# A change to a kernel

A Trainium2 kernel in raw Bass. Each change is traced through the code before it is run; then its result is given, and at the end why.

## The inputs

From the reference program:

~~~python
kernel_name = 'mk_gnn_resnorm_d1_gnn_r32_0fb87e'
~~~

The reference program's inputs, by name, type and shape:

~~~text
x: float32 [3125, 64]
src: int32 [103125]
dst: int32 [103125]
L0_gnn_l0_Wl: float32 [64, 256]
L0_gnn_l0_bl: float32 [256]
L0_gnn_l0_Wr: float32 [64, 256]
L0_gnn_l0_br: float32 [256]
L0_gnn_l0_att: float32 [4, 64]
L0_gnn_l0_bias: float32 [256]
L0_gnn_l1_Wl: float32 [256, 256]
L0_gnn_l1_bl: float32 [256]
L0_gnn_l1_Wr: float32 [256, 256]
L0_gnn_l1_br: float32 [256]
L0_gnn_l1_att: float32 [4, 64]
L0_gnn_l1_bias: float32 [256]
L0_gnn_l2_Wl: float32 [256, 256]
L0_gnn_l2_bl: float32 [256]
L0_gnn_l2_Wr: float32 [256, 256]
L0_gnn_l2_br: float32 [256]
L0_gnn_l2_att: float32 [4, 64]
L0_gnn_l2_bias: float32 [256]
L0_gnn_l3_Wl: float32 [256, 64]
L0_gnn_l3_bl: float32 [64]
L0_gnn_l3_Wr: float32 [256, 64]
L0_gnn_l3_br: float32 [64]
L0_gnn_l3_att: float32 [1, 64]
L0_gnn_l3_bias: float32 [64]
L0_gnn_ln_w: float32 [64]
L0_gnn_ln_b: float32 [64]
~~~

## The kernel

This version passes the check below. Parts that the changes do not touch are left out, as marked.

~~~python
from contextlib import ExitStack
import concourse.bass as bass
from concourse import mybir
F32 = mybir.dt.float32
BF16 = mybir.dt.bfloat16
I32 = mybir.dt.int32
U8 = mybir.dt.uint8
ALU = mybir.AluOpType
ACT = mybir.ActivationFunctionType
AX = mybir.AxisListType
P = 128
CT = 32
GT = 4
NG = CT // GT
HMAX = 4
LAG = NG + 5
PACE = 2 * CT + 1
BIG = 2.0 ** 100
SLOPE_ATT = 0.2
SLOPE_OUT = 0.01
EPS = 1e-5
PARTS = 3
MG = 13
MS = 7
SV = 20
SP_ = 3
SA = 4
DST0 = 2
SRC0 = 10
TURN0 = 13
LIST0 = 15
def ceil_div(a, b):
    return -(-a // b)
def lin(c, a, b):
    i, k = c
    return a * k + b if i is None else i * (2 * a) + (a * k + b)
def shift(c, d):
    return (c[0], c[1] + d)
def program(nc, x, src, dst, layers, ln_w, ln_b, out):
    N, F = x.shape
    E = src.shape[0]
    NB = ceil_div(N, P)
    OT = ceil_div(E, P)
    NC = ceil_div(OT + NB - 1, CT)
    NC += NC % 2
    NT = NC * CT
    TG = ceil_div(NT, P)
    NL = len(layers)
    HS = [lay["att"].shape[0] for lay in layers]
    FS = [h * F for h in HS]
    FP = [max(f, P) for f in FS]
    WR = [FP[l] + HMAX for l in range(NL)]
    WS = [FS[l] + 2 * HS[l] for l in range(NL)]
    KI = [F] + FS[:-1]
    KC = [ceil_div(k, P) for k in KI]
    KP = [min(k, P) for k in KI]
    WROW, WSUM, FMAX = max(WR), max(WS), max(FS)
    AREA = NB * WROW
    EDIV = max(d for d in range(1, P + 1) if E % d == 0)
    EROW = E // EDIV
    LASTN = N - (NB - 1) * P
    NPAD = (OT + 1) * P - E
    W_DMAS = [0]
    for l in range(NL):
        W_DMAS.append(W_DMAS[-1] + 16 * (2 * KC[l] + HS[l]))
    W_DMAS = W_DMAS[1:]
    V_DMAS = 16 * 3
    NK = [f // P for f in FP]
    UNITS_BEFORE = [sum(NC * NG * NK[m] for m in range(l)) for l in range(NL)]
    STARTS = [NB * q // MG for q in range(MG + 1)]
    SELF = [NB * q // MS for q in range(MS + 1)]
    group_of = [q for q in range(MG) for _ in range(STARTS[q], STARTS[q + 1])]
    with ExitStack() as ctx:
        def sb(name, shape, dt=F32):
            return ctx.enter_context(nc.sbuf_tensor(name, shape, dt))
        def sem(name):
            return ctx.enter_context(nc.semaphore(name))
        def dram(name, shape, dt=F32):
            return nc.dram_tensor(name, shape, dt, kind="Internal").ap()
# ... lines 80 to 85 left out
        ring = sb("ring", [P, 2 * CT * WROW])
# ... lines 87 to 89 left out
        ident = sb("ident", [P, P])
        iota_row = sb("iota_row", [P, P])
        iota_col = sb("iota_col", [P, 1])
# ... lines 93 to 132 left out
        bias_out = sb("bias_out", [P, FMAX])
        att_hi = sb("att_hi", [P, FMAX])
        att_lo = sb("att_lo", [P, FMAX])
        att_cols = sb("att_cols", [P, 2, 2 * CT - HMAX])
        node_mask = sb("node_mask", [P, NB])
        bias_part = sb("bias_part", [PARTS, 2, 2 * FMAX], BF16)
        bias_rows = sb("bias_rows", [PARTS, 2 * FMAX], BF16)
        ones_rows = sb("ones_rows", [PARTS, P], BF16)
        lnw = sb("lnw", [P, 2, F])
        tiny = sb("tiny", [P, 8])
        ps_z = ctx.enter_context(nc.psum_tensor("ps_z", [P, 3, 512], F32))
        ps_p = ctx.enter_context(nc.psum_tensor("ps_p", [P, 512], F32))
        ps_s = ctx.enter_context(nc.psum_tensor("ps_s", [P, 512], F32))
        ps_m = ctx.enter_context(nc.psum_tensor("ps_m", [P, 512], F32))
        ps_o = ctx.enter_context(nc.psum_tensor("ps_o", [P, 2, 512], F32))
        WIN = NC * (P + 2)
        SPARE = 2 * AREA + P
        assert SPARE + 4 * FMAX + 8 * NB * HMAX + 2 * (NT + 1) <= 2 * CT * WROW and AREA + NB * P + WIN <= SPARE
        spare = ring[:, SPARE:]
        weights = spare[:, 0:4 * FMAX].rearrange("p (k f) -> p k f", k=2)
        small = spare[:, 4 * FMAX:4 * FMAX + 8 * NB * HMAX].rearrange("p (k n) -> p k n", k=8)
        pads = weighted[0:1, 0, :, :].rearrange("o t f -> o (t f)")[:, 0:2 * NPAD].bitcast(I32).rearrange("o (k e) -> o k e", k=2)
        tmp = relu_z[:, :, :, :, :].rearrange("p a t k e -> p (a t k e)").rearrange("p (k f) -> p k f", f=FMAX)
        assert AREA + 4 * FMAX <= CT * WR[0] and max(WR) == WR[0] and (NC - 1) % 2 == 1
        bias_in, bias_rest = (ring[0:PARTS, AREA + k * 2 * FMAX:AREA + (k + 1) * 2 * FMAX] for k in range(2))
        PM_L, PM_F, PM_C, PM_B = P, 2 * P, 3 * P, 3 * P + 2
        PP_PROB, PP_MAX, PP_IOTA, PP_MERGE = 0, P, 2 * P, 3 * P
# ... lines 160 to 163 left out
        dve_own = sem("dve_own")
        counts_ready = sem("counts_ready")
        counts_sum = sem("counts_sum")
        runs_ready = sem("runs_ready")
        rows_in = sem("rows_in")
        keys_ready = sem("keys_ready")
# ... lines 170 to 180 left out
        lists_ready = sem("lists_ready")
        pens_copied = sem("pens_copied")
        pens_ready = sem("pens_ready")
        x_room = sem("x_room")
        x_in = sem("x_in")
        att_room = sem("att_room")
        vectors_in = sem("vectors_in")
        weights_in = sem("weights_in")
        att_ready = sem("att_ready")
        bias_ready = sem("bias_ready")
        h_ready = sem("h_ready")
        turned = sem("turned")
        turned_out = sem("turned_out")
        projected = sem("projected")
        parted = sem("parted")
        second = sem("second")
# ... lines 197 to 241 left out
        def area(which, width):
            o = which * AREA
            return ring[:, o:o + NB * width].rearrange("p (b f) -> p b f", b=NB)
        def turned_in(l):
            return ring[:, AREA:AREA + KC[l] * NB * P].rearrange("p (k n) -> p k n", k=KC[l])
        x_place = acc[:, :, 0:F]
        def layer_in(l, b, k):
            return x_place[:, b, :] if l == 0 else area(0, WR[l - 1])[:, b, k * P:k * P + KP[l]]
        def halves(n):
            return [(q, q * P, min((q + 1) * P, n)) for q in range(ceil_div(n, P))]
        def rest_of(b, n):
            return tmp[:, 2 + b % 6, 0:n]
        def bank(b):
            return (ps_o[:, 0, :], ps_o[:, 1, :], ps_s[:, :], ps_m[:, :])[b % 4]
        before_pens = pen_b[:, :, :].rearrange("p c e -> p (c e)").bitcast(F32)
        def prep(o, n, dt=F32):
            v = before_pens[:, o:o + n]
            return v if dt == F32 else v.bitcast(dt)
        TP = TG * P
# ... lines 261 to 290 left out
        def rows(l, x2, t, n):
            s = (x2 * CT + t) * WR[l]
            return ring[:, s:s + n * WR[l]].rearrange("p (t w) -> p t w", t=n)
        def slots(c, old, new):
            def due(g):
                if g < LAG - NG:
                    return (shift(c, -2), g + 2 * NG - LAG) if old else None
                return (shift(c, -1), g + NG - LAG) if new else None
            return [(g, due(g - 1), due(g), due(g + 1)) for g in range(NG)]
        DRAIN = LAG - 1
        def late(l, c, g):
            n = (c[1] - (l + 1) * NC) * NG + g + DRAIN
            return n if n >= 0 else None
        def edge_phase(eng, l, run):
            b = l * NC
            for c, scores, softmax, old, new in ((b, True, False, False, False), (b + 1, True, True, False, True)):
                run((None, c), scores, softmax, slots((None, c), old, new))
            for k in range(2, NC):
                run((None, b + k), True, True, slots((None, b + k), True, True))
            for c, scores, softmax, old, new in ((b + NC, False, True, True, True), (b + NC + 1, False, False, True, False)):
                run((None, c), scores, softmax, slots((None, c), old, new))
        def blocks_of(eng, l, c, t, n):
            _, v = nc.values_load_multi_w_load_instructions(
                block_row[0:1, bass.ds(local(l, c, CT, t + 1), n)], engines={eng.engine}, min_val=0, max_val=NB - 1,
                skip_runtime_bounds_check_because="a count of block ends not after the tile, of NB - 1 in all")
            return v
        def blocks_of_group(eng, l, c, g):
            _, v = nc.values_load_multi_w_load_instructions(
                block_bytes.bitcast(I32)[0:1, bass.ds(local(l, c, NG, g), 1)], engines={eng.engine}, min_val=0,
                max_val=(NB - 1) * 0x01010101,
                skip_runtime_bounds_check_because="four counts of block ends, one per byte, of NB - 1 in all")
            return [(v[0] >> 24 if k == GT - 1 else (v[0] >> 8 * k) & 255 if k else v[0] & 255)
                    .with_bounds(min_val=0, max_val=NB - 1) for k in range(GT)]
        def y_root(q):
            return tiny[:, 6:7] if q == 0 else small[:, 4, 0:NB]
        def par(c):
            return c[1] % 2
        def unit(l, c, g, j):
            return UNITS_BEFORE[l] + ((c[1] - l * NC) * NG + g) * NK[l] + j
        def local(l, c, a, b):
            return lin(shift(c, -l * NC), a, b)
        def at_least(eng, s, value):
            if not isinstance(value, int) or value > 0:
                eng.wait_ge(s, value)
        def broadcast(v, n=P):
            return v.rearrange("(o f) -> o f", o=1).partition_broadcast(n)[:, 0, :]
        @block.sync
        def _(sp):
# ... lines 339 to 353 left out
            def load_vectors(l):
                lay = layers[l]
                for q, name in enumerate(("bl", "br")):
                    sp.dma_start(bias_in[:, q * FS[l]:(q + 1) * FS[l]], broadcast(lay[name], PARTS)).then_inc(vectors_in, 16)
                sp.dma_start(att_hi[:, 0:FS[l]], broadcast(lay["att"].rearrange("h f -> (h f)"))).then_inc(vectors_in, 16)
            def load_weights(l):
                lay = layers[l]
# ... lines 361 to 371 left out
            def local_destinations(l, c, j):
                at_least(sp, oht_ready, lin(c, NG // 2, j - 1))
                sp.dma_start(locbc[:, j % 2, :],
                             loc_d[bass.ds(local(l, c, CT, j * 2 * GT), 2 * GT), :]
                             .rearrange("t e -> (t e)").rearrange("(o f) -> o f", o=1).partition_broadcast(P)[:, 0, :]
                             ).then_inc(loc_in[j % 2], 16)
# ... lines 378 to 403 left out
            for l in range(NL):
                if l > 0:
                    load_weights(l)
                for q in range(MG):
                    b0, b1 = STARTS[q], STARTS[q + 1]
                    sp.wait_ge(q_taken, l * NB + b1)
                    sp.dma_start(table[l][b0 * P:b1 * P, :].rearrange("(b p) f -> p b f", p=P),
                                 area(0, WR[l])[:, b0:b1, :]).then_inc(table_out, 16)
                sp.dma_start(bias_out[:, 0:FS[l]], broadcast(layers[l]["bias"])).then_inc(bias_ready, 16)
                if l == 0:
                    local_destinations(0, (None, 0), 0)
# ... lines 415 to 435 left out
        def _(pool):
            n = [0]
            def link(ins):
                n[0] += 1
                ins.then_inc(pool_own, 1)
                pool.wait_ge(pool_own, n[0])
# ... lines 442 to 462 left out
            def gather(l, c, first):
# ... lines 464 to 466 left out
                for g in range(NG):
                    at_least(pool, prepared, lin(c, NG, g + 1 - 2 * NG))
                    pool.sem_inc(pool_go, 1)
                    for k in range(GT):
                        t = g * GT + k
                        at_least(pool, summed, lin(c, CT, t - PACE))
                        pool.indirect_dma_start(rows(l, x2, t, 1)[:, 0, :], None, table[l][:, :],
                                                bass.IndirectOffsetOnAxis(ap=src_e[:, local(l, c, CT, t):local(l, c, CT, t) + 1], axis=0)
                                                ).then_inc(gathered[x2 * NG + g], 16)
            def vectors(l):
                fs = FS[l]
                pool.wait_ge(vectors_in, V_DMAS * (l + 1))
                pool.tensor_scalar(att_lo[:, 0:fs], att_hi[:, 0:fs], SLOPE_ATT, None, ALU.mult)
                link(pool.tensor_copy(bias_part[:, 0, 0:2 * fs], bias_in[:, 0:2 * fs]))
                pool.tensor_scalar(att_hi[:, 0:fs], att_hi[:, 0:fs], 1.0 - SLOPE_ATT, None, ALU.mult)
                link(pool.tensor_tensor(bias_rest[:, 0:2 * fs], bias_in[:, 0:2 * fs], bias_part[:, 0, 0:2 * fs], ALU.subtract))
                link(pool.tensor_copy(bias_part[:, 1, 0:2 * fs], bias_rest[:, 0:2 * fs]))
                link(pool.tensor_tensor(bias_rest[:, 0:2 * fs], bias_rest[:, 0:2 * fs], bias_part[:, 1, 0:2 * fs], ALU.subtract))
                pool.tensor_scalar(bias_rest[:, 0:2 * fs], bias_rest[:, 0:2 * fs], ident[0:PARTS, 2:3], None, ALU.mult)
                link(pool.tensor_scalar(bias_part[:, 0, 0:2 * fs], bias_part[:, 0, 0:2 * fs], ident[0:PARTS, 0:1], None, ALU.mult))
                link(pool.tensor_scalar(bias_part[:, 1, 0:2 * fs], bias_part[:, 1, 0:2 * fs], ident[0:PARTS, 1:2], None, ALU.mult))
                link(pool.tensor_tensor(bias_part[:, 0, 0:2 * fs], bias_part[:, 0, 0:2 * fs], bias_part[:, 1, 0:2 * fs], ALU.add))
                link(pool.tensor_tensor(bias_rows[:, 0:2 * fs], bias_part[:, 0, 0:2 * fs], bias_rest[:, 0:2 * fs], ALU.add))
                pool.wait_ge(weights_in, W_DMAS[l])
                hh = HS[l]
                if hh < HMAX:
                    pool.memset(att_new[:, :, hh:HMAX], 0.0)
                link(pool.tensor_scalar(att_new[:, :, 0:hh], att_new[:, :, 0:hh], 1.0 - SLOPE_ATT, None, ALU.mult))
                pool.sem_inc(att_ready, 1)
            def list_rows():
                pool.wait_ge(padded, 16 * (4 + 2 * (E % P > 0)))
                pool.wait_ge(runs_ready, 1)
                for g in range(TG):
                    pool.indirect_dma_start(dst_r[:, g * P:(g + 1) * P], None, dst_d[:, :],
                                            bass.IndirectOffsetOnAxis(ap=run_i[:, g:g + 1], axis=0)).then_inc(rows_in, 16)
                for g in range(TG):
                    pool.indirect_dma_start(src_r[:, g * P:(g + 1) * P], None, src_d[:, :],
                                            bass.IndirectOffsetOnAxis(ap=run_i[:, g:g + 1], axis=0)).then_inc(src_rows_in, 16)
            def node_phase(l):
                fs = FS[l]
                vectors(l)
                if l == 0:
# ... lines 509 to 512 left out
                for b in range(NB):
                    if l > 0 and b == STARTS[group_of[b]] and group_of[b] + 3 < MG:
                        merge(l - 1, group_of[b] + 3)
                    pool.wait_ge(parted, l * NB + b + 1)
                    if l * NB + b >= 2:
                        pool.wait_ge(q_taken, l * NB + b - 1)
                    pool.tensor_tensor(tmp[:, b % 2, 0:fs], area(0, WR[l])[:, b, 0:fs], att_lo[:, 0:fs],
                                       ALU.mult).then_inc(q_ready, 1)
                    if b >= 1:
                        third_part(l, b - 1)
                third_part(l, NB - 1)
            def third_part(l, b):
                fs = FS[l]
                pool.wait_ge(second, l * NB + b + 1)
                for q, f0, f1 in halves(fs):
                    ins = pool.tensor_tensor(xr_parts[2][q][:, b, 0:f1 - f0], rest_of(b, fs)[:, f0:f1],
                                             xr_parts[1][q][:, b, 0:f1 - f0], ALU.subtract)
                ins.then_inc(third, 1)
            def merge(l, q):
                hh = HS[l]
                if q == 0:
                    pool.wait_ge(table_again, 16 * (l + 1))
                    pool.wait_ge(merge_weights, l + 1)
                b0, b1 = STARTS[q], STARTS[q + 1]
                xs = area(0, WR[l])[:, b0:b1, 0:FS[l]].rearrange("p b (h f) -> p b h f", h=hh)
                w = small[:, 7, :].rearrange("p (b h) -> p b h", b=NB)[:, b0:b1, 0:hh]
                pool.tensor_tensor(xs, xs, w.unsqueeze(3).broadcast_to([P, b1 - b0, hh, F]), ALU.mult).then_inc(self_ready, 1)
            def late_weigh(l, c, g):
                hh = HS[l]
                if late(l, c, g) == 0:
                    pool.wait_ge(prepared, lin(c, NG, g))
                pool.wait_ge(sm_a, lin(c, SA, 3))
                pool.wait_ge(summed, lin(c, CT, GT * (g - 1)))
                pool.tensor_tensor(weighted[:, g % 2, :, 0:hh * (F + 1)].rearrange("p t (h f) -> p t h f", h=hh)[:, :, :, 0:F],
                                   rows(l, par(c), g * GT, GT)[:, :, 0:FS[l]].rearrange("p t (h f) -> p t h f", h=hh),
                                   prob_e[:, par(c), g * GT:(g + 1) * GT, 0:hh].unsqueeze(3).broadcast_to([P, GT, hh, F]),
                                   ALU.mult).then_inc(prepared, 1)
# ... lines 550 to 564 left out
        def _(act):
            def relu(l, c, g):
                nk = NK[l]
                ut = GT // nk
                at_least(act, scored, lin(c, NG, g - 1))
                for j in range(nk):
                    u = unit(l, c, g, j)
                    act.wait_ge(z_ready, u + 1)
                    ins = act.activation(relu_z[:, g % 2, j * ut:(j + 1) * ut, 0:nk, :],
                                         ps_z[:, u % 3, :].rearrange("p (t k e) -> p t k e", t=ut, k=nk), ACT.Relu)
                ins.then_inc(relu_ready, 1)
            def linear_part(l, c):
                act.activation(linear[:, :].rearrange("p (k g h) -> p k g h", k=GT, g=NG),
                               rows(l, par(c), 0, CT)[:, :, FP[l]:FP[l] + HMAX].rearrange("p (g k) h -> p k g h", k=GT),
                               ACT.Copy).then_inc(linear_ready, 1)
            def exponentials(l, c):
                act.wait_ge(sm_v, lin(c, SV, 19))
                act.activation(prob_t[:, :], shifted[:, :], ACT.Exp).then_inc(sm_a, 1)
                act.activation(rescale[:, :], carry_col[:, 2:], ACT.Exp).then_inc(sm_a, 1)
            def per_edge(l, c):
                act.wait_ge(sm_p, lin(c, SP_, 3))
                for d, o in ((prob_e, PP_PROB), (max_e, PP_MAX)):
                    act.activation(d[:, par(c), :, :].rearrange("p (g k) h -> p k g h", k=GT),
                                   ps_p[:, o:o + P].rearrange("p (k g h) -> p k g h", k=GT, g=NG),
                                   ACT.Copy).then_inc(sm_a, 1)
            def row_penalties(l, c):
                at_least(act, sm_v, lin(c, SV, 8 - SV))
                for d, v in ((heads_pen_f[:, :, 1:CT + 1], row_pen_f), (heads_pen_b[:, :, :], row_pen_b)):
                    ins = act.activation(d, v[:, bass.ds(local(l, c, 1, 0), 1), :].broadcast_to([1, HMAX, CT]), ACT.Copy)
                ins.then_inc(row_pen, 1)
            def weight_columns(l, c, g):
                h = HS[l]
                w = weighted[:, g % 2, :, :]
                act.wait_ge(sm_a, lin(c, SA, 4))
                at_least(act, summed, lin(c, CT, GT * (g - 1)))
                t = slice(g * GT, (g + 1) * GT)
                act.activation(w[:, :, 0:h * (F + 1)].rearrange("p t (h f) -> p t h f", h=h)[:, :, :, F],
                               prob_e[:, par(c), t, 0:h], ACT.Copy)
                act.activation(w[:, :, h * (F + 1):h * (F + 2)], max_e[:, par(c), t, 0:h],
                               ACT.Copy).then_inc(columns, 1)
# ... lines 605 to 620 left out
            def pen_copies():
                for j, (pen, c0, n) in enumerate(pen_parts):
                    act.wait_ge(pens_copied, j + 1)
                    act.activation(pen[:, c0:c0 + n, :], ps_z[:, j % 3, 0:n * P].rearrange("p (c e) -> p c e", c=n),
                                   ACT.Copy).then_inc(pens_ready, 1)
            for l in range(NL):
                for b in range(NB + 2):
# ... lines 628 to 639 left out
                    if b >= 2:
                        act.wait_ge(rest_ready, l * NB + b - 1)
                        for q, f0, f1 in halves(FS[l]):
                            ins = act.activation(xr_parts[1][q][:, b - 2, 0:f1 - f0], rest_of(b - 2, FS[l])[:, f0:f1], ACT.Copy)
                        ins.then_inc(second, 1)
                if l == 0:
# ... lines 646 to 655 left out
        def _(pe):
            pe.wait_ge(const_ready, 2)
            pe.wait_ge(ends_ready, 1)
            pe.matmul(ps_m[0:NB - 1, 0:1], ends[0:EDIV, :], ones[0:EDIV, 0:1], start=True, stop=True).then_inc(ends_sum, 1)
            pe.wait_ge(counts_ready, 1)
            pe.matmul(ps_s[:, 0:NB - 1], ones[0:NB - 1, :], diag[0:NB - 1, :], start=True, stop=True).then_inc(counts_sum, 1)
            pe.wait_ge(runs_ready, 1)
            def turn_list(g):
                if g == 0:
                    pe.wait_ge(keys_ready, 1)
                else:
                    pe.wait_ge(taken, g)
                for k, w in enumerate((loc_w, src_w)):
                    ins = pe.transpose(ps_z[:, 2, k * P:(k + 1) * P], w[:, g * P:(g + 1) * P], ident[:, :])
                ins.then_inc(prep_turned, 1)
            def z_tile(l, c, g, k, blk):
# ... lines 672 to 678 left out
                for q in range(nk):
                    pe.matmul(zk[q], rows(l, x2, t, 1)[:, 0, q * P:(q + 1) * P], ident[:, :],
                              is_transpose=True, start=(q == 0), stop=False)
                if g % 2 == 0 and k == 0:
# ... lines 683 to 703 left out
            def softmax(l, c, step):
                pe.wait_ge(sm_v, lin(c, SV, (3, 14, 20)[step]))
                if step == 0:
                    pe.transpose(ps_m[0:1, PM_L:PM_L + P], run_fwd[:, P - 1:P], ident[:, :])
                    ins = pe.transpose(ps_m[0:1, PM_F:PM_F + P], run_bwd[:, 0:1], ident[:, :])
                elif step == 1:
                    for q, v in enumerate((run_fwd[0:1, :], run_bwd[0:1, :])):
                        pe.matmul(ps_m[:, PM_C + q:PM_C + q + 1], v,
                                  ones[0:1, 0:1], start=True, stop=True)
                    ins = pe.matmul(ps_m[:, PM_B:PM_B + HMAX], first_hot[:, :], boundary[:, 1, :], start=True, stop=True)
                else:
                    pe.wait_ge(sm_a, lin(c, SA, 1))
                    at_least(pe, prepared, lin(c, NG, 0))
                    if late(l, c, 0) is not None:
                        pe.wait_ge(hot, l * DRAIN + late(l, c, 0))
                    pe.transpose(ps_p[:, PP_PROB:PP_PROB + P], prob_t[:, :], ident[:, :])
                    ins = pe.transpose(ps_p[:, PP_MAX:PP_MAX + P], max_last[:, :], ident[:, :])
                ins.then_inc(sm_p, 1)
            def sum_tile(l, c, g, k):
                if k == 0:
                    pe.wait_ge(columns, lin(c, NG, g + 1))
                    pe.wait_ge(prepared, lin(c, NG, g + 1))
                    if late(l, c, g) is not None:
                        pe.wait_ge(hot, l * DRAIN + late(l, c, g) + 1)
                at_least(pe, flushed, lin(c, CT, g * GT + k - 1))
                pe.matmul(ps_o[:, k % 2, 0:WS[l]], oh[:, g % 2, k, :], weighted[:, g % 2, k, 0:WS[l]],
                          start=True, stop=True).then_inc(summed, 1)
            def run_chunk(l):
                def run(c, scores, soft, plan):
                    for g, _, sums, _ in plan:
# ... lines 734 to 736 left out
                        for k in range(GT):
                            if scores:
                                z_tile(l, c, g, k, blks[k])
                            if sums:
                                sum_tile(l, *sums, k)
                            if soft and g == 4 and k == 0:
                                softmax(l, shift(c, -1), 2)
                            if scores_of and k == 1:
                                scores_of_group(l, *scores_of)
                        if soft and 0 < g < SP_:
                            softmax(l, shift(c, -1), g - 1)
                return run
            def total(q):
                pe.wait_ge(stat_ready, q + 1)
                pe.matmul(ps_m[:, q:q + 1], ones[:, :], tiny[:, q:q + 1], start=True, stop=True).then_inc(stat_sum, 1)
            for l in range(NL):
                if l == 0:
                    pe.wait_ge(x_in, 32)
                pe.wait_ge(att_ready, l + 1)
                for b in range(NB + 1):
                    if b < NB:
                        if b == STARTS[group_of[b]]:
                            pe.wait_ge(h_ready, l * MG + group_of[b] + 1)
                        at_least(pe, turned_out, l * NB + b - 1 if b >= 2 else 0)
                        for k in range(KC[l]):
                            ins = pe.transpose(ps_z[0:KP[l], b % 2, k * P:(k + 1) * P],
                                               layer_in(l, b, k), ident[:, :])
                        ins.then_inc(turned, 1)
                    if b == 0:
                        continue
                    a = b - 1
                    pe.wait_ge(turned_out, l * NB + a + 1)
                    if a >= 4:
                        pe.wait_ge(z_kept, l * NB + a - 3)
                    z = bank(a)[:, 0:2 * FS[l]]
                    for k in range(KC[l]):
                        pe.matmul(z, turned_in(l)[0:KP[l], k, a * P:(a + 1) * P],
                                  weights[0:KP[l], k, 0:2 * FS[l]], start=(k == 0), stop=False)
                    pe.matmul(z, ones_rows[:, :], bias_rows[:, 0:2 * FS[l]], start=False, stop=True).then_inc(projected, 1)
                    if l == 0 and TURN0 <= a < TURN0 + TG:
                        turn_list(a - TURN0)
                if l == 0:
                    pe.wait_ge(taken, TG)
                    pe.wait_ge(lists_ready, 1)
                    for j, (pen, c0, n) in enumerate(pen_parts):
                        if j < 3:
                            pe.wait_ge(turned_out, NB)
                        else:
                            pe.wait_ge(pens_ready, j - 2)
                        pe.matmul(ps_z[:, j % 3, 0:n * P], copies,
# ... lines 787 to 794 left out
        def _(dve):
            n = [0]
            def link(ins):
                n[0] += 1
                ins.then_inc(dve_own, 1)
                dve.wait_ge(dve_own, n[0])
            dve.memset(run_row[:, :, :], -BIG)
            dve.memset(heads_pen_f[:, :, :], -BIG)
            dve.memset(czero, 0.0)
            dve.memset(block_row[:, 0:1], 0)
            dve.memset(att_cols[:, :, :], 0.0).then_inc(att_room, 1)
            dve.memset(x_place[:, NB - 1:NB, :], 0.0).then_inc(x_room, 1)
            link(dve.memset(carry_b[:, :, :], -BIG))
            dve.sem_inc(h_ready, MG)
            dve.wait_ge(const_ready, 2)
            dve.tensor_scalar(block_edge[:, :], iota_row[:, 0:NB - 1], float(P), float(P), ALU.mult, ALU.add)
            dve.tensor_scalar(edge_col, iota_col[:, 0:1], float(P), float(P), ALU.mult, ALU.add)
            dve.wait_ge(dst_in, 16)
            link(dve.tensor_copy(row_endf[0:EDIV, :], row_end[0:EDIV, :]))
            link(dve.tensor_scalar(ends[0:EDIV, :], block_edge[0:EDIV, :], row_endf[0:EDIV, 0:1], None, ALU.is_gt))
            dve.sem_inc(ends_ready, 1)
            dve.wait_ge(ends_sum, 1)
            link(dve.tensor_scalar(full[0:NB - 1, :], ps_m[0:NB - 1, 0:1], float(EDIV - 1), None, ALU.min))
            link(dve.tensor_copy(full_i[0:NB - 1, :], full[0:NB - 1, :]))
            dve.sem_inc(edge_rows, 1)
            dve.memset(row_pen_b[:, :, :], -BIG)
            link(dve.memset(carry_pen_b[:, :, :], -BIG))
            dve.wait_ge(edge_rows_in, 16)
            link(dve.tensor_scalar(edge_lt[0:NB - 1, :], edge_row[0:NB - 1, :], edge_col[0:NB - 1, 0:1], None, ALU.is_lt))
            link(dve.tensor_reduce(part[0:NB - 1, :], edge_lt[0:NB - 1, :], AX.X, ALU.add))
            link(dve.tensor_scalar(count[0:NB - 1, :], full[0:NB - 1, :], float(EROW), part[0:NB - 1, 0:1], ALU.mult, ALU.add))
            link(dve.tensor_scalar(diag[0:NB - 1, :], ident[0:NB - 1, 0:NB - 1], count[0:NB - 1, 0:1], None, ALU.mult))
            dve.sem_inc(counts_ready, 1)
            dve.wait_ge(counts_sum, 1)
            link(dve.tensor_copy(cnt_all, ps_s[:, 0:NB - 1]))
            link(dve.tensor_copy(cint, cnt_all))
            link(dve.tensor_scalar(cint, cint, P.bit_length() - 1, None, ALU.arith_shift_right))
            link(dve.tensor_copy(cfloor, cint))
            link(dve.tensor_scalar(cmod, cfloor, float(P), None, ALU.mult))
            link(dve.tensor_tensor(cdelta, cnt_all, cmod, ALU.is_gt))
            link(dve.tensor_tensor_scan(cmod, cdelta, czero, 0.0, ALU.add, ALU.add))
            link(dve.tensor_tensor(cfloor, cfloor, cmod, ALU.add))
            link(dve.tensor_copy(ps_p[:, PP_IOTA:PP_IOTA + P], iota_row[:, :]))
            dve.tensor_scalar(copies, tile_of, iota_col[0:CT, 0:1], -BIG, ALU.is_equal, ALU.mult)
            ge3 = ge.rearrange("p (g b) -> p g b", g=TG)
            ged3 = ged.rearrange("p (g b) -> p g b", g=TG)
            def wide(v):
                return v.unsqueeze(1).broadcast_to([P, TG, NB - 1])
            link(dve.tensor_tensor(ge3, tile_no[:, :].unsqueeze(2).broadcast_to([P, TG, NB - 1]), wide(cfloor), ALU.is_ge))
            link(dve.tensor_tensor(ged3, ge3, wide(cdelta), ALU.mult))
            link(dve.tensor_reduce(blk_f, ge3, AX.X, ALU.add))
            link(dve.tensor_reduce(run_f, ged3, AX.X, ALU.add))
            link(dve.tensor_tensor(run_f, tile_no[:, :], run_f, ALU.subtract))
            link(dve.tensor_scalar(run_i, run_f, float(OT), None, ALU.min))
            dve.sem_inc(runs_ready, 1)
            link(dve.tensor_copy(blk_i, blk_f))
            link(dve.tensor_scalar(blk128, blk_f, float(P), None, ALU.mult))
            def destinations():
                dve.wait_ge(rows_in, 16 * TG)
                dst3, loc3 = (v.rearrange("p (g e) -> p g e", g=TG) for v in (dst_r, loc_w))
                link(dve.tensor_tensor(loc3, dst3, blk128.unsqueeze(2).broadcast_to([P, TG, P]), ALU.subtract))
                link(dve.tensor_scalar(loc_bf, loc_w, float(P), None, ALU.is_lt))
                link(dve.scalar_tensor_tensor(out=valid, in0=loc_w, scalar=0.0, in1=loc_bf, op0=ALU.is_ge, op1=ALU.mult))
                link(dve.scalar_tensor_tensor(out=key_w, in0=dst_r, scalar=1.0, in1=valid, op0=ALU.add, op1=ALU.mult))
                dve.sem_inc(key_ready, 1)
                link(dve.scalar_tensor_tensor(out=loc_w, in0=loc_w, scalar=1.0, in1=valid, op0=ALU.add, op1=ALU.mult))
                link(dve.tensor_scalar(loc_w, loc_w, -1.0, None, ALU.add))
                link(dve.tensor_copy(loc_bf, loc_w))
                dve.sem_inc(key_ready, 1)
            def sources():
                dve.wait_ge(src_rows_in, 16 * TG)
                link(dve.tensor_copy(src_w, src_r))
                dve.sem_inc(keys_ready, 1)
            def take_list(g):
                dve.wait_ge(prep_turned, g + 1)
                dve.tensor_copy(loc_e[:, g * P:(g + 1) * P], ps_z[:, 2, 0:P])
                link(dve.tensor_copy(src_e[:, g * P:(g + 1) * P], ps_z[:, 2, P:2 * P]))
                dve.sem_inc(taken, 1)
            def penalty(o, v):
                return dve.tensor_scalar(o, v, -1.0, BIG, ALU.add, ALU.mult)
# ... lines 875 to 901 left out
            def node_phase(l):
# ... lines 903 to 912 left out
                def heads(v):
                    return v.rearrange("p (h f) -> p h f", h=hh)
                def linear_columns(b):
                    dve.wait_ge(q_ready, l * NB + b + 1)
                    if FP[l] > fs:
                        dve.wait_ge(z_kept, l * NB + b + 1)
                    dve.tensor_reduce(tab[:, b, FP[l]:FP[l] + hh], heads(tmp[:, b % 2, 0:fs]), AX.X, ALU.add).then_inc(q_taken, 1)
                for b in range(NB):
                    if l > 0 and b == STARTS[group_of[b]] and group_of[b] + 2 < MG:
                        merge(l - 1, group_of[b] + 2)
                    xr = bank(b)[:, fs:2 * fs]
# ... lines 924 to 926 left out
                    for q, f0, f1 in halves(fs):
                        ins = dve.tensor_tensor(rest_of(b, fs)[:, f0:f1], xr[:, f0:f1], xr_parts[0][q][:, b, 0:f1 - f0],
                                                ALU.subtract)
                    ins.then_inc(rest_ready, 1)
                    if FP[l] > fs:
                        dve.memset(tab[:, b, fs:WR[l]], 0.0)
                    dve.tensor_tensor(acc[:, b, 0:fs], tab[:, b, 0:fs], xr, ALU.add).then_inc(z_kept, 1)
                    if l > 0 or b >= 7:
                        due = [b - 1] if b >= 1 else []
                    else:
                        due = [2 * b - 8, 2 * b - 7] if b >= 4 else []
                    for a in due:
                        linear_columns(a)
                    if l == 0:
                        if b == DST0:
                            destinations()
                        elif b == SRC0:
                            sources()
                        elif TURN0 <= b < TURN0 + TG:
                            take_list(b - TURN0)
                        list_part(b)
                linear_columns(NB - 1)
                dve.wait_ge(q_taken, (l + 1) * NB)
                dve.tensor_copy(s_self[:, :, 0:hh], tab[:, :, FP[l]:FP[l] + hh]).then_inc(q_kept, 1)
            def self_scores(l, q):
                hh, fs = HS[l], FS[l]
                b0, b1 = SELF[q], SELF[q + 1]
                z = acc[:, b0:b1, 0:fs]
                part = weighted[:, 0, 0, 0:(b1 - b0) * hh].rearrange("p (b h) -> p b h", h=hh)
                if q == 0:
                    dve.wait_ge(z_kept, (l + 1) * NB)
                    dve.wait_ge(q_kept, l + 1)
                dve.scalar_tensor_tensor(out=z, in0=z, scalar=0.0,
                                         in1=att_hi[:, 0:fs].unsqueeze(1).broadcast_to([P, b1 - b0, fs]),
                                         op0=ALU.max, op1=ALU.mult).then_inc(self_scored, 1)
                dve.wait_ge(self_scored, l * MS + q + 1)
                dve.tensor_reduce(part, z.rearrange("p b (h f) -> p b h f", h=hh), AX.X, ALU.add).then_inc(self_summed, 1)
                dve.wait_ge(self_summed, l * MS + q + 1)
                dve.tensor_tensor(s_self[:, b0:b1, 0:hh], s_self[:, b0:b1, 0:hh], part, ALU.add)
                dve.memset(acc[:, b0:b1, :], 0.0).then_inc(acc_clear, 1)
            def one_hot_t(l, c, j):
                dve.wait_ge(loc_in[j % 2], lin(c, 32, 16 * (j // 2 + 1)))
                at_least(dve, z_ready, unit(l, c, 2 * j - 2, 0))
                dve.tensor_scalar(oht[:, j % 2, :], locbc[:, j % 2, :], iota_col[:, 0:1], None,
                                  ALU.is_equal).then_inc(oht_ready, 1)
            def softmax(l, c, step):
                def done(k):
                    dve.wait_ge(sm_v, lin(c, SV, k))
                hh = HS[l]
                cl = local(l, c, 1, 0)
                def of_chunk(v):
                    return v[:, bass.ds(cl, 1)]
                def flat(v):
                    return v.rearrange("p c e -> p (c e)")
                def by_tile(o):
                    return ps_m[0:1, o:o + P].rearrange("o (k g h) -> o h g k", k=GT, g=NG)
                def placed(v):
                    return v[0:1, :].rearrange("o (k g h) -> o h g k", k=GT, g=NG)
                def tiles(v, a, b):
                    return v[:, :, a:b].rearrange("o h (g k) -> o h g k", k=GT)
                if step == 0:
# ... lines 988 to 990 left out
                    dve.tensor_tensor_scan(run_fwd[:, :], flat(of_chunk(pen_f)), score[:, :], -BIG,
                                           ALU.add, ALU.max).then_inc(sm_v, 1)
                    dve.tensor_tensor_scan(run_bwd[:, ::-1], flat(of_chunk(pen_b)), score[:, ::-1],
                                           -BIG, ALU.add, ALU.max).then_inc(sm_v, 1)
                elif step == 1:
                    dve.wait_ge(sm_p, lin(c, SP_, 1))
# ... lines 997 to 1001 left out
                    dve.tensor_tensor_scan(run_row[:, :, :].rearrange("o h t -> o (h t)"),
                                           heads_pen_f[:, :, :].rearrange("o h t -> o (h t)"),
                                           run_in[:, :, :].rearrange("o h t -> o (h t)"), -BIG,
                                           ALU.add, ALU.max).then_inc(sm_v, 1)
                    done(6)
                    dve.tensor_tensor_scan(back_row[:, :, :].rearrange("o h t -> o (h t)")[:, ::-1],
                                           heads_pen_b[:, :, :].rearrange("o h t -> o (h t)")[:, ::-1],
                                           back_in[:, :, :].rearrange("o h t -> o (h t)")[:, ::-1], -BIG,
                                           ALU.add, ALU.max).then_inc(sm_v, 1)
                    done(7)
                    dve.tensor_tensor(placed(run_fwd), tiles(run_row, 0, CT),
# ... lines 1013 to 1018 left out
                    dve.tensor_tensor(boundary[:, 0, :], run_in[:, :, 0], back_row[:, :, 0],
                                      ALU.subtract).then_inc(sm_v, 1)
                    done(10)
                    dve.tensor_copy(placed(run_bwd), tiles(carry_b, 0, CT)).then_inc(sm_v, 1)
# ... lines 1023 to 1027 left out
                else:
# ... lines 1029 to 1031 left out
                    dve.tensor_tensor_scan(run_fwd[:, :], flat(of_chunk(pen_f)), score[:, :], carry_col[:, 0:1],
                                           ALU.add, ALU.max).then_inc(sm_v, 1)
                    dve.tensor_tensor_scan(run_bwd[:, ::-1], flat(of_chunk(pen_b)), score[:, ::-1],
                                           carry_col[:, 1:2], ALU.add, ALU.max).then_inc(sm_v, 1)
                    done(17)
                    dve.tensor_tensor(edge_max[:, :], run_fwd[:, :], run_bwd[:, :], ALU.max).then_inc(sm_v, 1)
                    done(18)
                    dve.tensor_tensor(shifted[:, :], score[:, :], edge_max[:, :], ALU.subtract).then_inc(sm_v, 1)
                    dve.scalar_tensor_tensor(out=max_last[:, ::-1], in0=flat(of_chunk(pen_b)), scalar=-1.0 / BIG,
                                             in1=edge_max[:, ::-1], op0=ALU.mult, op1=ALU.mult).then_inc(sm_v, 1)
            def one_hot(l, c, g):
                if g == 0:
                    dve.wait_ge(sm_a, lin(c, SA, 4))
                ins = dve.tensor_tensor(oh[:, g % 2, :, :], ps_p[:, PP_IOTA:PP_IOTA + P].unsqueeze(1).broadcast_to([P, GT, P]),
                                        loc_e[:, bass.ds(local(l, c, CT, g * GT), GT)].unsqueeze(2).broadcast_to([P, GT, P]),
                                        ALU.is_equal)
                if late(l, c, g) is not None:
                    ins.then_inc(hot, 1)
            def weigh(l, c, g):
                hh = HS[l]
                dve.wait_ge(sm_a, lin(c, SA, 4))
                dve.tensor_tensor(weighted[:, g % 2, :, 0:hh * (F + 1)].rearrange("p t (h f) -> p t h f", h=hh)[:, :, :, 0:F],
                                  rows(l, par(c), g * GT, GT)[:, :, 0:FS[l]].rearrange("p t (h f) -> p t h f", h=hh),
                                  ps_p[:, PP_PROB:PP_PROB + P].rearrange("p (k g h) -> p k g h", k=GT, g=NG)[:, :, g, 0:hh]
                                  .unsqueeze(3).broadcast_to([P, GT, hh, F]), ALU.mult).then_inc(prepared, 1)
            def flush(l, c, t, blk):
                hh = HS[l]
                if t == 0:
                    a = acc[:, bass.ds(blk, 1), 0:hh * (F + 1)].rearrange("p b (h f) -> p (b h) f", h=hh)
                    at_least(dve, flushed, lin(c, CT, 0))
                    dve.tensor_tensor(a, a, rescale[:, 0:hh].unsqueeze(2).broadcast_to([P, hh, F + 1]),
                                      ALU.mult).then_inc(rescaled, 1)
                    dve.wait_ge(rescaled, lin(c, 1, 1))
                a = acc[:, bass.ds(blk, 1), 0:WS[l]].rearrange("p b f -> p (b f)")
                at_least(dve, flushed, lin(c, CT, t))
                dve.wait_ge(summed, lin(c, CT, t + 1))
                dve.tensor_tensor(a, a, ps_o[:, t % 2, 0:WS[l]], ALU.add).then_inc(flushed, 1)
            def run_chunk(l):
                def run(c, scores, soft, plan):
                    for g, before, sums, ahead in plan:
                        if before and sums:
                            blks = blocks_of(dve, l, sums[0], sums[1] * GT - 1, GT)
                        elif sums:
                            blks = (None,) + blocks_of(dve, l, sums[0], sums[1] * GT, GT - 1)
                        elif before:
                            blks = blocks_of(dve, l, before[0], before[1] * GT + GT - 1, 1)
                        if scores and g == 0 and c[0] is None and c[1] == 0:
                            one_hot_t(l, c, 0)
                        if before:
                            flush(l, before[0], before[1] * GT + GT - 1, blks[0])
                        if soft and 0 < g <= SP_:
                            softmax(l, shift(c, -1), g - 1)
                        if c == (None, l * NC) and g < MS:
                            self_scores(l, g)
                        if sums:
                            if c == (None, l * NC + 1) and sums[1] == 0:
                                dve.wait_ge(acc_clear, (l + 1) * MS)
                            flush(l, sums[0], sums[1] * GT, blks[1])
                        if scores and g % 2 == 1:
                            one_hot_t(l, c, g // 2 + 1)
                        if ahead:
                            one_hot(l, *ahead)
                        if sums:
                            flush(l, sums[0], sums[1] * GT + 1, blks[2])
                        if ahead and late(l, *ahead) is None:
                            weigh(l, *ahead)
                        if sums:
                            flush(l, sums[0], sums[1] * GT + 2, blks[3])
                return run
            def merge_views(l):
                hh = HS[l]
                def v(k):
                    return small[:, k, :].rearrange("p (b h) -> p b h", b=NB)[:, :, 0:hh]
                w = ps_p[:, PP_MERGE:PP_MERGE + NB * HMAX].rearrange("p (b h) -> p b h", b=NB)[:, :, 0:hh]
                return hh, FS[l], v, w, acc[:, :, 0:hh * (F + 1)].rearrange("p b (h f) -> p b h f", h=hh)
# ... lines 1107 to 1154 left out
            def over_nodes(v):
                return v.unsqueeze(1).broadcast_to([P, NB, F])
            def over_features(v):
                return v.unsqueeze(2).broadcast_to([P, NB, F])
            def total(q, v):
                link(dve.tensor_reduce(small[:, 0, 0:NB], v, AX.X, ALU.add))
                link(dve.tensor_tensor(small[:, 0, 0:NB], small[:, 0, 0:NB], node_mask[:, :], ALU.mult))
                link(dve.tensor_reduce(tiny[:, q:q + 1], small[:, 0, 0:NB], AX.X, ALU.add))
                dve.sem_inc(stat_ready, 1)
                dve.wait_ge(stat_sum, q + 1)
                link(dve.tensor_scalar(tiny[:, 2 + q:3 + q], ps_m[:, q:q + 1], 1.0 / (N * F), None, ALU.mult))
            def inverse_root(y, v, t, q):
                dve.sem_inc(root_go, 1)
                dve.wait_ge(root_done, q + 1)
                link(dve.reciprocal(y, y_root(q)))
                link(dve.tensor_tensor(t, y, y, ALU.mult))
                link(dve.tensor_tensor(t, t, v, ALU.mult))
                link(dve.tensor_scalar(t, t, -0.5, 1.5, ALU.mult, ALU.add))
                link(dve.tensor_tensor(y, y, t, ALU.mult))
# ... lines 1174 to 1194 left out
LAYERS = 4
PART_NAMES = ["Wl", "bl", "Wr", "br", "att", "bias"]
def kernel(**inputs):
# ... lines 1198 to 1203 left out
    def given(name):
        a = np.ascontiguousarray(inputs[name])
        arrays[f"in_{name}"] = a
        return nc.dram_tensor(f"in_{name}", a.shape, mb.dt.from_np(a.dtype), kind="ExternalInput").ap()
# ... lines 1208 to 1210 left out
    out = nc.dram_tensor("out", x.shape, mb.dt.float32, kind="ExternalOutput").ap()
# ... lines 1212 to 1215 left out
~~~

## The check

Each version is built for the chip and then run in the instruction-level simulator with its race detector on. The run must end, and the outputs must be finite and agree with the reference within bounds. A version can fail by a data race, a semaphore race, a deadlock, NaN or inf, wrong values, a read of memory that it has not written, or a refusal by the build. The simulator fills memory that was never written with NaN and refuses most reads of bytes that still belong to an earlier tile.

## Change 1, to the kernel above

~~~diff
--- before.py
+++ after.py
@@ -25,10 +25,11 @@
 SV = 20
 SP_ = 3
 SA = 4
-DST0 = 2
-SRC0 = 10
-TURN0 = 13
+DST0 = 4
+SRC0 = 12
+TURN0 = 15
 LIST0 = 15
+LATE0 = 7
 def ceil_div(a, b):
     return -(-a // b)
 def lin(c, a, b):
@@ -138,6 +139,7 @@
         bias_part = sb("bias_part", [PARTS, 2, 2 * FMAX], BF16)
         bias_rows = sb("bias_rows", [PARTS, 2 * FMAX], BF16)
         ones_rows = sb("ones_rows", [PARTS, P], BF16)
+        part_from = sb("part_from", [PARTS, PARTS])
         lnw = sb("lnw", [P, 2, F])
         tiny = sb("tiny", [P, 8])
         ps_z = ctx.enter_context(nc.psum_tensor("ps_z", [P, 3, 512], F32))
@@ -184,9 +186,11 @@
         x_room = sem("x_room")
         x_in = sem("x_in")
         att_room = sem("att_room")
+        att_scaled = sem("att_scaled")
         vectors_in = sem("vectors_in")
         weights_in = sem("weights_in")
         att_ready = sem("att_ready")
+        biases_ready = sem("biases_ready")
         bias_ready = sem("bias_ready")
         h_ready = sem("h_ready")
         turned = sem("turned")
@@ -476,17 +480,7 @@
             def vectors(l):
                 fs = FS[l]
                 pool.wait_ge(vectors_in, V_DMAS * (l + 1))
-                pool.tensor_scalar(att_lo[:, 0:fs], att_hi[:, 0:fs], SLOPE_ATT, None, ALU.mult)
-                link(pool.tensor_copy(bias_part[:, 0, 0:2 * fs], bias_in[:, 0:2 * fs]))
-                pool.tensor_scalar(att_hi[:, 0:fs], att_hi[:, 0:fs], 1.0 - SLOPE_ATT, None, ALU.mult)
-                link(pool.tensor_tensor(bias_rest[:, 0:2 * fs], bias_in[:, 0:2 * fs], bias_part[:, 0, 0:2 * fs], ALU.subtract))
-                link(pool.tensor_copy(bias_part[:, 1, 0:2 * fs], bias_rest[:, 0:2 * fs]))
-                link(pool.tensor_tensor(bias_rest[:, 0:2 * fs], bias_rest[:, 0:2 * fs], bias_part[:, 1, 0:2 * fs], ALU.subtract))
-                pool.tensor_scalar(bias_rest[:, 0:2 * fs], bias_rest[:, 0:2 * fs], ident[0:PARTS, 2:3], None, ALU.mult)
-                link(pool.tensor_scalar(bias_part[:, 0, 0:2 * fs], bias_part[:, 0, 0:2 * fs], ident[0:PARTS, 0:1], None, ALU.mult))
-                link(pool.tensor_scalar(bias_part[:, 1, 0:2 * fs], bias_part[:, 1, 0:2 * fs], ident[0:PARTS, 1:2], None, ALU.mult))
-                link(pool.tensor_tensor(bias_part[:, 0, 0:2 * fs], bias_part[:, 0, 0:2 * fs], bias_part[:, 1, 0:2 * fs], ALU.add))
-                link(pool.tensor_tensor(bias_rows[:, 0:2 * fs], bias_part[:, 0, 0:2 * fs], bias_rest[:, 0:2 * fs], ALU.add))
+                link(pool.tensor_scalar(att_lo[:, 0:fs], att_hi[:, 0:fs], SLOPE_ATT, None, ALU.mult))
                 pool.wait_ge(weights_in, W_DMAS[l])
                 hh = HS[l]
                 if hh < HMAX:
@@ -521,6 +515,7 @@
                     if b >= 1:
                         third_part(l, b - 1)
                 third_part(l, NB - 1)
+                pool.tensor_scalar(att_hi[:, 0:fs], att_hi[:, 0:fs], 1.0 - SLOPE_ATT, None, ALU.mult).then_inc(att_scaled, 1)
             def third_part(l, b):
                 fs = FS[l]
                 pool.wait_ge(second, l * NB + b + 1)
@@ -659,7 +654,6 @@
             pe.matmul(ps_m[0:NB - 1, 0:1], ends[0:EDIV, :], ones[0:EDIV, 0:1], start=True, stop=True).then_inc(ends_sum, 1)
             pe.wait_ge(counts_ready, 1)
             pe.matmul(ps_s[:, 0:NB - 1], ones[0:NB - 1, :], diag[0:NB - 1, :], start=True, stop=True).then_inc(counts_sum, 1)
-            pe.wait_ge(runs_ready, 1)
             def turn_list(g):
                 if g == 0:
                     pe.wait_ge(keys_ready, 1)
@@ -768,10 +762,14 @@
                     pe.wait_ge(turned_out, l * NB + a + 1)
                     if a >= 4:
                         pe.wait_ge(z_kept, l * NB + a - 3)
+                    if l == 0 and a == 2:
+                        pe.wait_ge(runs_ready, 1)
                     z = bank(a)[:, 0:2 * FS[l]]
                     for k in range(KC[l]):
                         pe.matmul(z, turned_in(l)[0:KP[l], k, a * P:(a + 1) * P],
                                   weights[0:KP[l], k, 0:2 * FS[l]], start=(k == 0), stop=False)
+                    if a == 0:
+                        pe.wait_ge(biases_ready, l + 1)
                     pe.matmul(z, ones_rows[:, :], bias_rows[:, 0:2 * FS[l]], start=False, stop=True).then_inc(projected, 1)
                     if l == 0 and TURN0 <= a < TURN0 + TG:
                         turn_list(a - TURN0)
@@ -798,6 +796,16 @@
                 n[0] += 1
                 ins.then_inc(dve_own, 1)
                 dve.wait_ge(dve_own, n[0])
+            def split_biases(l, r):
+                n = 2 * FS[l]
+                v = (bias_in[:, 0:n], bias_rest[:, 0:n], bias_rows[:, 0:n])
+                if r == 0:
+                    dve.wait_ge(vectors_in, V_DMAS * (l + 1))
+                link(dve.tensor_copy(bias_part[:, 0, 0:n], v[r]))
+                link(dve.scalar_tensor_tensor(out=v[r + 1], in0=bias_part[:, 0, 0:n], scalar=part_from[:, r + 1:r + 2],
+                                              in1=v[r], op0=ALU.mult, op1=ALU.add))
+                if r == PARTS - 2:
+                    dve.sem_inc(biases_ready, 1)
             dve.memset(run_row[:, :, :], -BIG)
             dve.memset(heads_pen_f[:, :, :], -BIG)
             dve.memset(czero, 0.0)
@@ -809,6 +817,8 @@
             dve.wait_ge(const_ready, 2)
             dve.tensor_scalar(block_edge[:, :], iota_row[:, 0:NB - 1], float(P), float(P), ALU.mult, ALU.add)
             dve.tensor_scalar(edge_col, iota_col[:, 0:1], float(P), float(P), ALU.mult, ALU.add)
+            for r in range(1, PARTS):
+                dve.tensor_scalar(part_from[:, r:r + 1], iota_col[0:PARTS, 0:1], float(r), -1.0, ALU.is_ge, ALU.mult)
             dve.wait_ge(dst_in, 16)
             link(dve.tensor_copy(row_endf[0:EDIV, :], row_end[0:EDIV, :]))
             link(dve.tensor_scalar(ends[0:EDIV, :], block_edge[0:EDIV, :], row_endf[0:EDIV, 0:1], None, ALU.is_gt))
@@ -825,6 +835,8 @@
             link(dve.tensor_scalar(count[0:NB - 1, :], full[0:NB - 1, :], float(EROW), part[0:NB - 1, 0:1], ALU.mult, ALU.add))
             link(dve.tensor_scalar(diag[0:NB - 1, :], ident[0:NB - 1, 0:NB - 1], count[0:NB - 1, 0:1], None, ALU.mult))
             dve.sem_inc(counts_ready, 1)
+            for r in range(PARTS - 1):
+                split_biases(0, r)
             dve.wait_ge(counts_sum, 1)
             link(dve.tensor_copy(cnt_all, ps_s[:, 0:NB - 1]))
             link(dve.tensor_copy(cint, cnt_all))
@@ -931,10 +943,10 @@
                     if FP[l] > fs:
                         dve.memset(tab[:, b, fs:WR[l]], 0.0)
                     dve.tensor_tensor(acc[:, b, 0:fs], tab[:, b, 0:fs], xr, ALU.add).then_inc(z_kept, 1)
-                    if l > 0 or b >= 7:
-                        due = [b - 1] if b >= 1 else []
+                    if l > 0 or 2 * (b - LATE0) + 1 >= b - 1:
+                        due = range(max(0, b - 1), b)
                     else:
-                        due = [2 * b - 8, 2 * b - 7] if b >= 4 else []
+                        due = range(max(0, 2 * (b - LATE0)), max(0, 2 * (b - LATE0) + 2))
                     for a in due:
                         linear_columns(a)
                     if l == 0:
@@ -956,6 +968,7 @@
                 if q == 0:
                     dve.wait_ge(z_kept, (l + 1) * NB)
                     dve.wait_ge(q_kept, l + 1)
+                    dve.wait_ge(att_scaled, l + 1)
                 dve.scalar_tensor_tensor(out=z, in0=z, scalar=0.0,
                                          in1=att_hi[:, 0:fs].unsqueeze(1).broadcast_to([P, b1 - b0, fs]),
                                          op0=ALU.max, op1=ALU.mult).then_inc(self_scored, 1)
@@ -1083,6 +1096,8 @@
                             softmax(l, shift(c, -1), g - 1)
                         if c == (None, l * NC) and g < MS:
                             self_scores(l, g)
+                        if c == (None, (l + 1) * NC + 1) and l < NL - 1 and 1 <= g < PARTS:
+                            split_biases(l + 1, g - 1)
                         if sums:
                             if c == (None, l * NC + 1) and sums[1] == 0:
                                 dve.wait_ge(acc_clear, (l + 1) * MS)
~~~

### Trace

1. The diff, in order.
- Constants: `DST0`, `SRC0`, `TURN0` become 4, 12, 15; `LATE0 = 7` is new.
- New SBUF `part_from` [3,3], new semaphores `att_scaled` and `biases_ready`.
- Pool `vectors`: the bias split and the early scaling of `att_hi` go; `att_lo` becomes linked.
- Pool `node_phase`: `att_hi` is scaled at the end, incrementing `att_scaled`.
- PE: `runs_ready` moves from before the node loop to `a == 2`; `biases_ready` is awaited at `a == 0`, before the bias matmul.
- DVE: `split_biases`, the `part_from` writes, two calls for layer 0, and calls in the drain chunk for later layers.
- DVE `node_phase`: the `due` lists for l = 0 change.
- DVE `self_scores`: waits for `att_scaled`.

2. Does the split compute the same three parts? `part_from[:, r]` is −1 where the partition index is at least r, else 0. After r = 0, `bias_rest` holds b on partition 0 and b − bf16(b) on partitions 1 and 2. After r = 1, partition 0 of `bias_rows` receives bf16(b), partition 1 the rounded remainder, partition 2 the second remainder. Columns 1 and 2 are the only ones read, and both are written. Operands are SBUF, all start at partition 0, and the pointer scalar is fp32. The values are right.

3. Are the `part_from` writes finished before use? They carry no link, but linked DVE instructions stand between them and `split_biases(0, 0)`, among them `row_endf` and `ends`. Their waited `dve_own` increments cover the earlier DVE writes, since ScalarE and VectorE queues are strict FIFO. `iota_col` is covered by `const_ready >= 2`. Closed.

4. `att_hi`: `att_lo` reads it under a link, and the scaling comes after `third_part(l, NB - 1)`. `self_scores` waits for `att_scaled >= l + 1` at q = 0, and later q follow on the same engine. The DMA that next overwrites `att_hi` is in `load_vectors`; its wait is left out. The printed consumer is closed by the new wait.

5. PSUM after `runs_ready` moves. Banks for a = 0 and 1 are `ps_o[:, 0]` and `ps_o[:, 1]`; a = 2 is `ps_s`, a = 3 is `ps_m`. `cnt_all` reads `ps_s` before `runs_ready`, and PE waits for that at a = 2. The read of `ps_m` into `full` precedes `counts_ready`, which PE still awaits. PSUM is covered.

6. What else did the removed waits order? The SBUF places:
- `bias_in` is `ring[0:3, AREA:AREA + 2*FMAX]`; `bias_rest` is the next 2·FMAX columns.
- `turned_in(l)` is `ring[:, AREA:AREA + KC*NB*P]`. For layer 0, block 0 at k = 0 is columns AREA to AREA+127.
Both start at the same column, and partitions 0 to 2 lie inside the F rows. The turned copy of block 0 therefore overwrites `bias_in`.
Before the change, Pool finished every read of `bias_in` before `pool.sem_inc(att_ready, 1)`, and PE awaited `att_ready` before transposing. The overlay was closed there.

7. Is it closed now for l = 0? DVE order: `h_ready` += MG, then `counts_ready` = 1, then `split_biases(0, 0)` and `(0, 1)`, then `counts_sum`, and much later `runs_ready`. PE order: `counts_ready >= 1`, the count matmul, `x_in >= 32`, `att_ready >= 1`, `h_ready >= 1`, transpose of block 0, `turned` = 1. Then b = 1: transpose of block 1, `turned` = 2, and `turned_out >= 1`. Only afterwards come the matmul for a = 0 and `pe.wait_ge(biases_ready, 1)`.
`att_ready` now depends on `vectors_in`, `weights_in` and Pool's own work, none of it the split. PE itself waits for `turned_out >= 1` before it waits for `biases_ready`, so blocks 0 and 1 are written without the new semaphore. The copy that increments `turned_out` is in left-out lines, but those are unchanged and cannot name a new semaphore. The printed waits leave the `turned_in` write unordered with the DVE reads of `bias_in`. A left-out wait for `runs_ready` on the ACT, SP or Pool path ahead of that write would close it; none is printed there.

8. Middle and later layers: `split_biases(l + 1, 0)` and `(l + 1, 1)` run at g = 1 and 2 of chunk `(l + 1) * NC + 1`. Old PE reads of `bias_rows` end with the `projected` steps of layer l. Whether `h_ready` of layer l + 1 follows the split rests on left-out merge code, though node_phase of that layer is later on DVE. No printed fault.

9. The `due` lists at l = 0. b = 0 to 6 give an empty range; b = 7 gives 0, 1; b = 8 gives 2, 3; b = 12 gives 10, 11; b = 13 gives 12. Every index is taken once. The last, NB − 1, is taken after the loop.

10. Who frees `rest_of`, `tmp[:, 2 + b % 6]`? b = 1 and b = 7 share slot 3. Pool reads rest 1 in `third_part(0, 1)`, in its iteration b = 2, after `pool.wait_ge(q_taken, 1)`. `q_taken` = 1 needs `linear_columns(0)`, now at DVE b = 7, after DVE has written rest 7. Previously it ran at b = 4. DVE lines 924 to 926 are left out:
- without a wait on `third` there, DVE overwrites rest 1 before Pool reads it, and already at b = 6 its write is unordered against `third_part(0, 0)`, since no `q_ready` has been observed;
- with a wait for `third >= 2` at b = 7, DVE waits for Pool and Pool for DVE: a hang.
Both branches fail.

11. Ranking. The `turned_in`/`bias_in` overlap is met at the first block, before DVE reaches b = 6 or 7 of the node phase. The slot cycle of step 10 comes later, and is a race or a hang depending on unseen lines. The forecast is a data race first, on the ring columns at AREA, with a deadlock as the main alternative.

Verdict before the run: it fails with a data race (chance of passing: 6 in 100).

### Result

The version failed with a data race.

~~~text
RaceCondition: Single-core race (core 0)
WRITE(ring) without proper synchronization with prior op READ(ring) which is DVE instruction #23, but this WRITE is only synchronized with DVE instructions through #21.
Prior Instruction I-128737 : DVE TensorScalarPtr wait:S[dve_own]>=11 out=[dt.float32@ring_set+7012:[[16640, 3], [1, 512]]] in=[dt.bfloat16@bias_part_set:[[1024, 3], [1, 512]], dt.float32@part_from_set+1:[[3, 3], [1, 1]], dt.float32@ring_set+6500:[[16640, 3], [1, 512]]] op0=AluOpType.mult reverse0=False op1=AluOpType.add reverse1=False apply_transpose=False is_tensor_scalar_addr=False is_scalar_tensor_tensor=True is_tensor_tensor_scan=False negate_second_output=False  update:S[dve_own]++1
Current Instruction I-16977 : ACT Activation wait:S[turned]>=1 out=[dt.float32@ring_set+6500:[[16640, 64], [1, 128]]] in=[dt.float32@ps_z_set:[[1536, 64], [1, 128]], 0, 1, 0] func=ActivationFunctionType.Copy  update:S[turned_out]++1
~~~

## Trying a fix

Step 7 found it: ACT writes columns 6500 on after `turned` >= 1 while DVE #23 still reads `bias_in` there. PE must await `biases_ready` before transposing; no ring place is free. Also, `LATE0 = 7` likely closes step 10's cycle, and `>=` skips index 10 at b = 12.

~~~diff
--- before.py
+++ after.py
@@ -30,5 +30,5 @@
 TURN0 = 15
 LIST0 = 15
-LATE0 = 7
+LATE0 = 6
 def ceil_div(a, b):
     return -(-a // b)
@@ -748,4 +748,5 @@
                     pe.wait_ge(x_in, 32)
                 pe.wait_ge(att_ready, l + 1)
+                pe.wait_ge(biases_ready, l + 1)
                 for b in range(NB + 1):
                     if b < NB:
@@ -769,6 +770,4 @@
                         pe.matmul(z, turned_in(l)[0:KP[l], k, a * P:(a + 1) * P],
                                   weights[0:KP[l], k, 0:2 * FS[l]], start=(k == 0), stop=False)
-                    if a == 0:
-                        pe.wait_ge(biases_ready, l + 1)
                     pe.matmul(z, ones_rows[:, :], bias_rows[:, 0:2 * FS[l]], start=False, stop=True).then_inc(projected, 1)
                     if l == 0 and TURN0 <= a < TURN0 + TG:
@@ -944,5 +943,5 @@
                         dve.memset(tab[:, b, fs:WR[l]], 0.0)
                     dve.tensor_tensor(acc[:, b, 0:fs], tab[:, b, 0:fs], xr, ALU.add).then_inc(z_kept, 1)
-                    if l > 0 or 2 * (b - LATE0) + 1 >= b - 1:
+                    if l > 0 or 2 * (b - LATE0) + 1 > b - 1:
                         due = range(max(0, b - 1), b)
                     else:
~~~

Every `turned` increment now follows both splits, so ACT cannot overwrite their input. DVE reaches the splits without any node transpose, so the wait adds no cycle. With `LATE0 = 6`, index 0 is taken before b = 7, b = 10 takes 8 and 9, and b = 11 takes 10. The remaining risk is a left-out overlay that the early `runs_ready` wait once ordered, or the later drain splits. A pass is more likely than not. Chance of passing: 72 in 100.

The patched version passed the check.

The run confirms that the patched version passes; it was not run on a chip. The patch cures the overlay, since the copy must await the layer's split. It gives up the overlap of that split with the transposes of blocks 0 and 1. A wait on ACT before its first copy would also serve. "no ring place is free" is not shown by the printed lines. "without any node transpose" holds for layer 0 alone. The `LATE0` cure guesses at a left-out wait, and no run tested either `due` hunk alone.

## Why change 1 failed

The deciding rule, that a write over bytes still being read must be ordered after the read, comes from the message and the code. In the first kernel Pool read `bias_in` before `pool.sem_inc(att_ready, 1)`, so `att_ready` protected the overlay. A chip could be harmed: the Trainium skill's architecture page calls unsynchronised concurrent access a real hazard, and an early copy would corrupt the biases.

The trace in hindsight. The forecast was right. Steps 6 and 7 decided it.

Step 9 is false: "b = 12 gives 10, 11". At b = 12, `2 * (b - LATE0) + 1 >= b - 1` is 11 >= 11, so `due` is 11 alone. b = 11 gave 8, 9, so block 10 is skipped and "Every index is taken once" fails. `q_taken` then stays short of NB, which DVE awaits after the loop (not run). The patched version's `>` with `LATE0 = 6` takes 8, 9 at b = 10 and 10 at b = 11.

Step 10 rested on left-out lines. `LATE0 = 6` takes block 0 before rest 7 is written, so the patched version lacks that cycle. Its pass makes an unseen wait, hence a hang at 7, likely (not run). Step 7's doubt about a closing wait is settled: none exists.

To carry over. When reads of a buffer that shares bytes with a later buffer move to another engine, check which semaphore held back the overwriting copy, and that the new wait stands before the first such copy. When a catch-up schedule is rewritten, evaluate its switching condition at the exact trip where equality holds.
